# A change to a kernel

A Trainium2 kernel in raw Bass. Each change is traced through the code before it is run; then its result is given, and at the end why.

## The inputs

From the reference program:

~~~python
kernel_name = 'mk_gps_d1_gnn_r8_05a2e4'
~~~

The reference program's inputs, by name, type and shape:

~~~text
x: float32 [6250, 256]
src: int32 [106250]
dst: int32 [106250]
L0_gnn_W1: float32 [256, 256]
L0_gnn_b1: float32 [256]
L0_gnn_W2: float32 [256, 256]
L0_gnn_b2: float32 [256]
L0_gnn_a: float32 [1]
L0_mix_Wqkv: float32 [1536, 256]
L0_mix_Wout: float32 [256, 512]
L0_mix_bout: float32 [256]
L0_ffn_gamma: float32 [256]
L0_ffn_beta: float32 [256]
L0_ffn_Wr: float32 [256, 8]
L0_ffn_br: float32 [8]
L0_ffn_W1: float32 [8, 256, 512]
L0_ffn_b1: float32 [8, 512]
L0_ffn_W2: float32 [8, 512, 256]
L0_ffn_b2: float32 [8, 256]
~~~

## The kernel

This version passes the check below. Parts that the changes do not touch are left out, as marked.

~~~python
import concourse.bass as bass
from concourse import mybir
from contextlib import ExitStack
P = 128
class Chain:
    def __init__(self, engine, semaphore):
        self.engine, self.semaphore, self.count, self.step = engine, semaphore, 0, None
    def __call__(self, instruction):
        self.mark(instruction)
        self.wait()
    def mark(self, instruction):
        instruction.then_inc(self.semaphore, 1)
        self.count += 1
    def wait(self, but=0):
        self.engine.wait_ge(self.semaphore, self.count - but if self.step is None else self.step + (self.count - but))
    def enter(self, i, per_turn):
        self.step, self.per_turn, self.at_entry = i * per_turn, per_turn, self.count
    def leave(self, turns):
        assert self.count - self.at_entry == self.per_turn, (self.count - self.at_entry, self.per_turn)
        self.count, self.step = self.at_entry + self.per_turn * turns, None
def gps_layer(nc, x, src, dst, gnn_w1, gnn_b1, gnn_w2, gnn_b2, gnn_a, wqkv, wout, bout,
              gamma, beta, wr, br, ffn_w1, ffn_b1, ffn_w2, ffn_b2, out):
    f32, i32, f16 = mybir.dt.float32, mybir.dt.int32, mybir.dt.float16
# ... lines 24 to 26 left out
    ds = bass.ds
    N, F = x.shape
    E = src.shape[0]
    KT = F // P
    NB = -(-N // P)
    LAST = N - (NB - 1) * P
    COLS, REST = E // P, E % P
    U = 16
    EC = -(-(COLS + 1) // U) * U
    NC = -(-((E + NB * (P - 1)) // P) // U) * U
    HC = NC // 2
    NW = -(-NC // P)
    TURNS, SORT_TURNS = NC // U, EC // U
    SC_TURNS = 12
    SW = 64
    SC_FROM = 2 * SC_TURNS
    HE = EC // 2
# ... lines 44 to 47 left out
    IB = 4
    FC = F + 1
    RING = 16
    def width(p):
        return FC if p < 2 else F
    def banked(p):
        return 4 if p < 2 else 8
    def group(p):
        return 2 if p < 2 else 4
    SG = 4
    LEAD = 8
    OH = 8
# ... lines 60 to 68 left out
    NE, D, H = ffn_w1.shape
    HT = H // P
    G = 4
    FOLD = 16
    ER = 4
# ... lines 74 to 79 stand in the diff
    ctx = ExitStack()
    with ctx:
        def sb(name, shape, dt):
            return ctx.enter_context(nc.sbuf_tensor(name, shape, dt))
        def sem(name):
            return ctx.enter_context(nc.semaphore(name))
        def dram(name, shape, dt=f32):
            return nc.dram_tensor(name, shape, dt).ap()
        ctx.enter_context(nc.allow_non_contiguous_dma("the last column of edges"))
        PS = ctx.enter_context(nc.psum_tensor("PS", [P, 8, 512], f32))
        tables = [dram(f"table{p}", (NB * P, F)) for p in range(4)]
        blk_dram = [dram(f"blk_dram{o}", (P, NW), i32) for o in range(2)]
# ... lines 92 to 99 left out
        scattered_d = dram("scattered_d", (P * NC, 1), i32)
        skip_d = dram("skip_d", (NB * P, F))
        accs = [sb(f"acc{n}", [P, NB, FC], f32) for n in range(2)]
        REGION = 13000
        region = sb("region", [P, REGION], f32)
        gbuf = sb("gbuf", [P, U, FC], f32)
        ohg = sb("ohg", [P, U, P], f32)
# ... lines 107 to 113 stand in the diff
        iota_1 = sb("iota_1", [P, P], f16)
        iota_w = sb("iota_w", [P, NW], f32)
        lower = sb("lower", [P, P], f32)
        ones = sb("ones", [P, P], f32)
        ident = sb("ident", [P, P], f32)
        cen = sb("cen", [P, P], f32)
        z16 = sb("z16", [P, P], f16)
        inv = sb("inv", [P, 2, NB], f32)
        vecs = sb("vecs", [P, 3, F], f32)
        a_col = sb("a_col", [P, 1], f32)
        gmat = sb("gmat", [P, KT, F], f32)
        def carve(base, sizes):
            views, at = {}, 0
            for name, (shape, dt) in sizes.items():
# ... lines 128 to 132 left out
                if dt is not f32:
# ... lines 134 to 140 left out
            assert at <= base.shape[1], (at, base.shape)
            return views
        acc_flat = [a[:, :, :].rearrange("p b f -> p (b f)") for a in accs]
        gbuf_flat = gbuf[:, :, :].rearrange("p b f -> p (b f)")
        ohg_flat = ohg[:, :, :].rearrange("p b f -> p (b f)")
        ge = carve(ohg_flat, {"ge": ((NW, NB), f32)})["ge"]
        scattered = ohg_flat[:, NW * NB:NW * NB + NC].bitcast(i32)
        r = carve(region, {
            "edges": ((2, EC), i32), "key16": ((EC,), f16), "pos": ((EC,), f32), "chunk0": ((EC,), f32),
            "slot0": ((EC,), f32), "fa0": ((EC,), f32), "fb0": ((EC,), f32)})
        ring1 = carve(region, {"ohc": ((RING, NC), f16), "ohs": ((RING, P), f16), "ti": ((2, EC), i32),
                               "ohv": ((2 * RING, P), f16), "unp": ((NC,), i32)})
        at_ohv = RING * (NC + P) // 2 + 2 * EC
# ... lines 154 to 160 stand in the diff
        ohc, ohs = [ring0["ohc"], ring1["ohc"]], [ring0["ohs"], ring1["ohs"]]
        r.update(r1)
        edges, key16, pos, ti, row_of = (r[k] for k in ("edges", "key16", "pos", "ti", "row_of"))
        chunk_of = [r["chunk0"], r["chunk1"]]
        slot_of = [r["slot0"], r["slot1"]]
        field_a = [r["fa0"], r["fa1"]]
        field_b = [r["fb0"], r["fb1"]]
        ohv = r["ohv"].rearrange("p (k f) n -> p k f n", f=2)
        small = sb("small", [P, 8, SW], f32)
        nch, endc, first, mean_c, rstd_c, var_c, tmp_c = (small[:, k, :] for k in range(7))
        nega = small[:, 7, 0:1]
        stats7, mv7 = sb("stats7", [P, R7, 6], f32), sb("mv7", [P, R7, 2], f32)
        nch_i = sb("nch_i", [P, 2], i32)
        bw = sb("bw", [P, NW], f32)
        bw_i = sb("bw_i", [P, NW], i32)
        x_sb = acc_flat[1][:, 0:NB * F].rearrange("p (b f) -> p b f", f=F)
# ... lines 177 to 183 stand in the diff
            ln[k] for k in ("behind", "spread", "blocks_before", "blocks_upto", "nch_b"))
        mx = carve(region, {
            "wkv": ((KT, 2 * INNER), f32), "wq": ((PAIRS, F), f32), "woutT": ((PAIRS, F), f32),
# ... lines 187 to 192 left out
        fr = carve(region, {"w1": ((NE, KT, H), f32), "b2r": ((NE, F), f32), "w2g": ((KT, F), f32),
                            "gb": ((2, KT), f32), "wr": ((KT, NE), f32), "br": ((NE,), f32),
                            "skip": ((G, F), f32), "resid": ((G, F), f32)})
        fa_ = carve(acc_flat[0], {"w2": ((NE, HT, F), f32), "b1r": ((NE, H), f32), "shift": ((KT, P), f32)})
# ... lines 197 to 201 left out
        fs = sb("fs", [P, 800], f32)
        sm = carve(fs, {"inv": ((G,), f32), "stats": ((G, 6), f32), "mv": ((G, 2), f32), "rstd": ((5, G), f32), "nega": ((1,), f32),
                        "lg": ((G, NE), f32), "top": ((G, 8), f32), "topi": ((G, 8), u32),
                        "tv": ((2, NB), f32), "key": ((2, NB), f32), "pad": ((1,), f32),
                        "tok": ((NCE + ER,), i32), "dest": ((NCE,), i32), "wgt": ((NCE,), f32),
                        "eid": ((NCE + ER,), i32), "tokb": ((ER,), i32), "destb": ((ER,), i32)})
        fb_ = carve(ohg_flat, {"pos": ((NK,), f32), "run": ((NK,), f32), "oh": ((NK,), f32), "chunk": ((NK,), f32),
                               "slot": ((NK,), f32), "ti": ((2, NK), i32), "val": ((NK,), f32), "w": ((4, NB), f32),
                               "wt": ((2, NB), f32), "cnt": ((NE,), f32), "nch": ((NE,), f32), "nchi": ((2, NE), i32),
                               "endc": ((NE,), f32), "base": ((NE,), f32)})
        fc = carve(gbuf_flat, {"ohs": ((CE7, P), f32), "ohc": ((CE7, NCE), f32), "ohv": ((CE7, 2, NCE), f32)})
        fd = carve(gbuf_flat, {"iw": ((NCE + ER,), f32), "ge": ((NCE + ER, NE), f32), "ew": ((NCE + ER,), f32),
                               "dummy": ((NCE,), f32), "none": ((NCE,), f32), "a": ((NCE,), f32)})
        fe = carve(gbuf_flat, {"xg": ((ER, F), f32), "h": ((2, H), f32), "hT": ((2, H), f32), "y": ((ER, F), f32)})
        xT = carve(ohg_flat, {"xT": ((2, F), f32)})["xT"]
        yl = [gbuf_flat[:, n * 2 * G * F:(n + 1) * 2 * G * F].rearrange("p (b j f) -> p b j f", b=G, j=2) for n in range(2)]
        s_pad, s_const, s_raw = sem("s_pad"), sem("s_const"), sem("s_raw")
        s_edges, s_x, s_w, s_vec = sem("s_edges"), sem("s_x"), sem("s_w"), sem("s_vec")
        s_dve, s_pool = sem("s_dve"), sem("s_pool")
        s_bw = [sem(f"s_bw{o}") for o in range(2)]
        s_mask, s_hist, s_nch, s_first, s_carry, s_rank, s_put = [
            sem(n) for n in ("s_mask", "s_hist", "s_nch", "s_first", "s_carry", "s_rank", "s_put")]
        s_bwd, s_bwr = [[sem(f"{n}{o}") for o in range(2)] for n in ("s_bwd", "s_bwr")]
        s_oh, s_ohs, s_sorted, s_idx = [[sem(f"{n}{o}") for o in range(2)] for n in ("s_oh", "s_ohs", "s_sorted", "s_idx")]
        s_used = sem("s_used")
# ... lines 227 to 235 stand in the diff
        s_hz, s_hr = sem("s_hz"), sem("s_hr")
        s_wkv, s_wkvc, s_xtl, s_kv, s_sq, s_var, s_sdv, s_kn, s_dots = [
            sem(n) for n in ("s_wkv", "s_wkvc", "s_xtl", "s_kv", "s_sq", "s_var", "s_sdv", "s_kn", "s_dots")]
        s_dz, s_dcp, s_pp, s_ppc, s_gm, s_gmc = [sem(n) for n in ("s_dz", "s_dcp", "s_pp", "s_ppc", "s_gm", "s_gmc")]
        s_sl, s_mix, s_res, s_st = [sem(n) for n in ("s_sl", "s_mix", "s_res", "s_st")]
        s_wd, s_wl, s_settled = [sem(n) for n in ("s_wd", "s_wl", "s_settled")]
        s_fw = sem("s_fw")
        (s_gt, s_gtc, s_u, s_z, s_v1, s_d1, s_fold, s_shift, s_xf, s_xfd, s_xfree, s_xft, s_xftc, s_lg, s_lgc,
         s_ei, s_ed, s_ex, s_ecnt, s_etot, s_eoh, s_eohv, s_eused, s_eopen, s_esort, s_iw, s_ready,
         s_it, s_t1e, s_c1, s_up, s_b1, s_ge, s_t2, s_c2, s_dn, s_b2, s_scl, s_yfreed, s_add, s_od) = [sem(n) for n in (
# ... lines 246 to 248 left out
        s_fl = [sem(f"s_fl{n}") for n in range(2)]
        s_ys = [sem(f"s_ys{k}") for k in range(ER)]
# ... lines 251 to 257 stand in the diff
            j = k % banked(p)
            return PS[:, 4 + j, 0:FC] if p < 2 else PS[:, 4 + j // 2, (j % 2) * F:(j % 2 + 1) * F]
        def rows(d, b, n=1):
            return d[ds(b * P, n * P), :].rearrange("(b p) f -> p b f", p=P)
        def by_group(engine, first, second, third, link=None, links=0):
# ... lines 263 to 265 left out
            with engine.Fori(0, (NG - 2) // 2) as i:
                if link is not None:
                    link.enter(i, links)
# ... lines 269 to 272 left out
            if link is not None:
                link.leave((NG - 2) // 2)
# ... lines 275 to 280 left out
        def settle(engine):
            engine.sem_inc(s_settled, 1)
        block = ctx.enter_context(nc.Block())
        @block.sync
        def _(sp):
            sp.wait_ge(s_pad, 2)
            for n, e in enumerate((dst, src)):
                sp.dma_start(edges[:, n, 0:COLS], e[0:COLS * P].rearrange("(p c) -> p c", p=P)).then_inc(s_edges, 16)
# ... lines 289 to 292 left out
            sp.dma_start(ln["w1"], gnn_w1.rearrange("(k p) f -> p k f", p=P)).then_inc(s_w, 16)
# ... lines 294 to 305 left out
            sp.dma_start(scattered_d.rearrange("(p c) a -> p (c a)", c=NC), scattered).then_inc(s_emptied, 16)
            sp.wait_ge(s_wkvc, 2)
            sp.dma_start(wkv_d, ln["wkv"]).then_inc(s_wd, 16)
            sp.dma_start(wout_d, ln["woutT"]).then_inc(s_wd, 16)
            for b in range(NB + 2):
                if b < NB:
                    sp.wait_ge(s_xn, b + 1)
                    sp.dma_start(xn_d[b * P:(b + 1) * P, :], ln["xn"][:, b % R7, :]).then_inc(s_lnd[PART_OF[b % R7]], 16)
                if b >= 2:
                    sp.wait_ge(s_t1c, b - 1)
                    sp.dma_start(tables[0][(b - 2) * P:(b - 1) * P, :], ln["t1"][:, (b - 2) % R7, :]).then_inc(s_lnd[PART_OF[(b - 2) % R7]], 16)
                if b < NB:
                    sp.wait_ge(s_xtc, b + 1)
                    sp.dma_start(xt_d[b * P:(b + 1) * P, :], ln["xt"][:, b % R7, :]).then_inc(s_lnd[PART_OF[b % R7]], 16)
            chunk_blocks(1)
            for h in range(2):
                sp.wait_ge(s_sc[h], SC_TURNS * U * 16)
            sp.dma_start(scattered, scattered_d.rearrange("(p c) a -> p (c a)", c=NC)).then_inc(s_scattered, 16)
            def store_table(p):
                for n in range(NR7):
# ... lines 326 to 332 stand in the diff
            sp.dma_start(mx["wq"], wqkv[0:INNER, :].rearrange("(q p) c -> p q c", p=P)).then_inc(s_wl, 16)
            store_table(0)
            with sp.Fori(0, NB) as i:
                sp.wait_ge(s_kv, i + 1)
                settle(sp)
# ... lines 338 to 340 left out
            with sp.Fori(0, NB) as i:
# ... lines 342 to 345 left out
                settle(sp)
# ... lines 347 to 349 left out
                settle(sp)
# ... lines 351 to 353 left out
            sp.dma_start(fr["b2r"], ffn_b2.rearrange("(a e) f -> a e f", a=1).broadcast_to([P, NE, F])).then_inc(s_fw, 16)
# ... lines 355 to 357 left out
            sp.dma_start(fr["br"], br.unsqueeze(0).broadcast_to([P, NE])).then_inc(s_fw, 16)
            sp.wait_ge(s_tab, 48 * NR7)
            sp.dma_start(fa_["w2"], ffn_w2.rearrange("e (t p) f -> p e t f", p=P)).then_inc(s_fw, 16)
            sp.dma_start(fa_["b1r"], ffn_b1.rearrange("(a e) f -> a e f", a=1).broadcast_to([P, NE, H])).then_inc(s_fw, 16)
# ... lines 362 to 376 left out
            sp.sem_inc(s_yfreed, ER)
# ... lines 378 to 381 left out
            for k in range(ER):
                sp.wait_ge(s_g[k], XG0 + 16 * (NCE // ER + 1))
# ... lines 384 to 391 left out
        def _(pool):
            link = Chain(pool, s_pool)
            gp = nc.gpsimd
            gp.memset(edges, NB * P).then_inc(s_pad, 1)
            gp.memset(x_sb[:, NB - 1, :], 0.0).then_inc(s_pad, 1)
            gp.memset(scattered, 0).then_inc(s_empty, 1)
# ... lines 398 to 401 left out
            iota(iota_1[:, :], P, 1, 0).then_inc(s_const, 1)
            iota(iota_c[:, :], NC, 0, 0).then_inc(s_const, 1)
            iota(iota_w[:, :], NW, 0, NW).then_inc(s_const, 1)
            gp.memset(ones[:, :], 1.0).then_inc(s_const, 1)
            gp.memset(z16[:, :], 0.0).then_inc(s_const, 1)
# ... lines 407 to 412 left out
            link(gp.memset(behind[:, :], -1.0))
            gp.affine_select(out=behind[:, :], in_=behind[:, :], compare_op=ALU.is_ge, fill=0.0, base=0,
                             pattern=[[-1, P]], channel_multiplier=1).then_inc(s_const, 1)
            link(gp.memset(spread[:, :], 0.0))
            link(gp.memset(spread[:, NB - 1:NB], 1.0))
            gp.memset(spread[:, NB - 1 + HALF:NB + HALF], 1.0).then_inc(s_const, 1)
            link(gp.memset(blocks_before[:, 0:HALF], 1.0))
            link(gp.memset(blocks_before[:, HALF:P], 0.0))
            gp.affine_select(out=blocks_before[:, 0:HALF], in_=blocks_before[:, 0:HALF], compare_op=ALU.is_gt, fill=0.0, base=0,
                             pattern=[[1, HALF]], channel_multiplier=-1).then_inc(s_const, 1)
            link(gp.memset(blocks_upto[:, :], 1.0))
            gp.affine_select(out=blocks_upto[:, :], in_=blocks_upto[:, :], compare_op=ALU.is_ge, fill=0.0, base=0,
                             pattern=[[1, SW]], channel_multiplier=-1).then_inc(s_const, 1)
            link(gp.memset(row_of[:, :, :], 0.0))
            link(gp.affine_select(out=row_of[:, :, :], in_=row_of[:, :, :], compare_op=ALU.not_equal, fill=float(P), base=0,
                                  pattern=[[-1, NB], [0, P]], channel_multiplier=1))
            gp.affine_select(out=row_of[:, :, :], in_=row_of[:, :, :], compare_op=ALU.not_equal, fill=1.0, base=-HALF,
                             pattern=[[-1, NB], [0, P]], channel_multiplier=1).then_inc(s_const, 1)
            pool.wait_ge(s_const, 13)
            link(gp.tensor_copy(cen[:, :], ident[:, :]))
            for h in range(P // DH):
                q = cen[h * DH:(h + 1) * DH, h * DH:(h + 1) * DH]
                link(gp.tensor_scalar(q, q, -1.0 / DH, None, ALU.add))
            link(gp.memset(sm["pad"], 0.0))
            gp.affine_select(out=sm["pad"], in_=sm["pad"], compare_op=ALU.is_gt, fill=float(NE), base=LAST,
                             pattern=[[0, 1]], channel_multiplier=-1).then_inc(s_const, 1)
# ... lines 439 to 471 stand in the diff
                pool.wait_ge(s_lnd[n], NR7 * PART[n] * 48)
            pool.wait_ge(s_wd, 32)
# ... lines 474 to 476 left out
            pool.wait_ge(s_idx[1], 1)
# ... lines 478 to 487 left out
            gp.iota(fb_["val"], pattern=[[1, 2], [2 * P, NB]], base=1, channel_multiplier=2,
                    allow_small_or_imprecise_dtypes=True).then_inc(s_ei, 1)
            with pool.Fori(0, NK // CE7) as i:
                pool.wait_ge(s_eoh, i + 1)
                for f, v in enumerate((fb_["val"], fb_["wt"].rearrange("p j b -> p (j b)"))):
                    if f == 0:
                        gp.tensor_tensor(fc["ohv"][:, :, 0, :], fc["ohc"], v[:, ds(i * CE7, CE7)].unsqueeze(2).broadcast_to([P, CE7, NCE]), ALU.mult).then_inc(s_eohv, 1)
            pool.wait_ge(s_esort, 1)
            gp.iota(fd["iw"], pattern=[[1, NCE + ER]], base=0, channel_multiplier=0, allow_small_or_imprecise_dtypes=True).then_inc(s_iw, 1)
            gp.iota(fd["dummy"], pattern=[[P, NCE]], base=2 * NB * P + 1, channel_multiplier=1, allow_small_or_imprecise_dtypes=True).then_inc(s_iw, 1)
            def gather(k, count):
                pool.wait_ge(s_it, count)
                settle(pool)
                gp.indirect_dma_start(fe["xg"][:, k, :], None, xf_d, bass.IndirectOffsetOnAxis(sm["tokb"][:, k:k + 1], 0)).then_inc(s_g[k], 16)
# ... lines 502 to 505 left out
            with pool.Fori(0, NCE // ER) as i:
                for k in range(ER):
                    gather(k, i * ER + (ER + k + 1))
                    pool.wait_ge(s_scl, i * ER + (k + 1))
                    settle(pool)
                    gp.indirect_dma_start(ye_d, bass.IndirectOffsetOnAxis(sm["destb"][:, k:k + 1], 0), fe["y"][:, k, :], None).then_inc(s_ys[k], 16)
        @block.scalar
        def _(act):
# ... lines 514 to 517 left out
            A(ln["wkv"], PS[:, 0:4, :].rearrange("p a b -> p (a b)"), ACT.Copy).then_inc(s_wkvc, 1)
            A(ln["woutT"], PS[:, 4:6, :].rearrange("p a b -> p (a b)"), ACT.Copy).then_inc(s_wkvc, 1)
# ... lines 520 to 522 left out
            def normalized(b):
# ... lines 524 to 526 left out
                A(ln["xn"][:, b % R7, :], x_sb[:, b, :], ACT.Identity,
                  bias=mean_c[:, b:b + 1], scale=rstd_c[:, b:b + 1]).then_inc(s_xn, 1)
            normalized(0)
            for b in range(NB + 2):
                if b + 1 < NB:
                    normalized(b + 1)
                act.wait_ge(s_rank, NB + b + 1)
                if b >= 2:
                    A(ln["t1"][:, (b - 2) % R7, :], PS[:, 6 + b % 2, 0:F], ACT.Copy).then_inc(s_t1c, 1)
                if b < NB:
                    A(ln["xt"][:, b % R7, :], PS[:, 4 + b % 2, 0:F], ACT.Copy).then_inc(s_xtc, 1)
            def sort_column(o, i, k):
                c = i * U + k
# ... lines 540 to 569 stand in the diff
                    act.wait_ge(s_kv, i + 2)
                    A(mx["sq"].rearrange("p h d -> p (h d)"), PS[:, 0:2, :].rearrange("p a b -> p (a b)"), ACT.Square).then_inc(s_sq, 1)
# ... lines 572 to 579 stand in the diff
                    act.wait_ge(s_fin, NR7 + n - 1)
                a = accs[1][:, n * R7:(n + 1) * R7, 0:F]
                A(negative[n % 2], a, ACT.Relu, scale=-1.0)
# ... lines 583 to 588 left out
                    m = A(mx["dots"][s, q, s], PS[s, 2, q * P + h * DH:q * P + (h + 1) * DH], ACT.Copy)
            m.then_inc(s_dcp, 1)
            act.wait_ge(s_pp, 1)
# ... lines 592 to 611 stand in the diff
            def act_second(q, par, n):
                low = xh[par][:, 0:n, :]
                act.wait_ge(s_z, q + 1)
                act.wait_ge(s_xfree, q + 1)
                settle(act)
# ... lines 617 to 620 left out
                settle(act)
# ... lines 622 to 641 left out
            with act.Fori(0, NCE // ER) as i:
                for k in range(ER):
                    act.wait_ge(s_t2, i * ER + (k + 1))
# ... lines 645 to 647 left out
                    act.wait_ge(s_b2, i * ER + (k + 3))
                    A(fe["y"][:, k, :], fe["y"][:, k, :], ACT.Copy, scale=sm["wgt"][:, ds(i * ER + k, 1)]).then_inc(s_scl, 1)
# ... lines 650 to 657 left out
        def _(dve):
# ... lines 659 to 677 left out
            def block_mask(b):
                TS(ln["mask"][:, b % MR, :], key16, float(b), None, ALU.is_equal).then_inc(s_mask, 1)
            def histogram(o):
                for b in range(NB):
                    if b >= MR:
                        dve.wait_ge(s_hist, o * NH + (b - MR) // 2 + 1)
                    block_mask(b)
            def carries(o):
                dve.wait_ge(s_hist, (o + 1) * NH)
# ... lines 687 to 699 left out
                TS(ln["carry"], ti[:, 1, :], first[:, 0:1], None, ALU.add).then_inc(s_carry, 1)
            def put(o, b):
                dve.wait_ge(s_rank, o * NB + b + 1)
                if b:
                    dve.wait_ge(s_put, o * NB + b)
                settle(dve)
                V.copy_predicated(pos.rearrange("p (h c) -> p h c", h=2),
                                  ln["mask"][:, b % MR, :].bitcast(u16).rearrange("p (h c) -> p h c", h=2),
                                  PS[:, 2 * (b % 2):2 * (b % 2) + 2, 0:HE]).then_inc(s_put, 1)
# ... lines 709 to 722 left out
            def fields(o):
                key, other = edges[:, o, :], edges[:, 1 - o, :]
# ... lines 725 to 727 left out
                link(V.tensor_copy(chunk_of[o][:, 0:EC], ti[:, 1, :]))
                link(TS(ti[:, 1, :], ti[:, 0, :], P - 1, None, ALU.bitwise_and))
                link(V.tensor_copy(slot_of[o][:, 0:EC], ti[:, 1, :]))
                link(TS(ti[:, 0, :], other, 2, None, ALU.logical_shift_right))
# ... lines 732 to 741 stand in the diff
            keys(0)
            histogram(0)
# ... lines 744 to 746 left out
            c = slice(0, SC_FROM * U)
            link(STT(out=ln["place"], in0=slot_of[0][:, c], scalar=float(NC), in1=chunk_of[0][:, c], op0=ALU.mult, op1=ALU.add))
            STT(out=ln["edge"], in0=field_a[0][:, c], scalar=1024.0, in1=field_b[0][:, c], op0=ALU.mult, op1=ALU.add).then_inc(s_places, 1)
            chunk_numbers(0)
            dve.wait_ge(s_x, 32)
            with dve.Fori(0, NR7) as i:
                link.enter(i, 3)
# ... lines 754 to 756 left out
                settle(dve)
# ... lines 758 to 760 left out
                link(V.tensor_copy(ln["mv"][:, ds(i * R7, R7), :], mv7[:, :, :]))
            link.leave(NR7)
            TS(var_c[:, 0:NB], ln["mv"][:, :, 1], EPS, None, ALU.add).then_inc(s_stat, 1)
# ... lines 764 to 767 left out
            STT(out=mean_c[:, 0:NB], in0=ln["mv"][:, :, 0], scalar=-1.0, in1=rstd_c[:, 0:NB], op0=ALU.mult, op1=ALU.mult).then_inc(s_ln, 1)
            def sort_column(o, i, k):
                c = i * U + k
                if o == 0 and k % SG == 0:
                    dve.wait_ge(s_used, (i - SC_FROM) * (U // SG) + (k // SG + 1))
                TS(ohc[o][:, k % RING, :], iota_c[:, :], chunk_of[o][:, ds(c, 1)], None, ALU.is_equal)
                TS(ohs[o][:, k % RING, :], iota_h[:, :], slot_of[o][:, ds(c, 1)], None, ALU.is_equal).then_inc(s_oh[o], 1)
            def unpack(o):
                dve.wait_ge(s_sorted[o], 1)
                a, b = ti.rearrange("p a b -> p (a b)")[:, 0:NC], r["unp"]
                link(V.tensor_copy(a.rearrange("p (h c) -> p h c", h=2), PS[:, 0:2, 0:HC]))
                link(V.tensor_copy(b.rearrange("p (h c) -> p h c", h=2), PS[:, 2:4, 0:HC]))
                if o == 0:
                    dve.wait_ge(s_scattered, 16)
                    t = idx[o][:, 0:NC]
# ... lines 783 to 786 left out
                link(TS(idx[o][:, 0:NC], b, 255, None, ALU.bitwise_and))
                link(V.tensor_copy(dl[o][:, 0:NC], idx[o][:, 0:NC]))
                V.memset(idx[o][:, NC:NC + U], 0)
                link(V.memset(dl[o][:, NC:NC + U], 0.0))
                link(TS(a, a, 2, None, ALU.logical_shift_left))
                link(TS(b, b, 8, None, ALU.logical_shift_right))
                TT(idx[o][:, 0:NC], a, b, ALU.bitwise_or).then_inc(s_idx[o], 1)
# ... lines 794 to 797 left out
            dve.wait_ge(s_xn, NB)
            dve.wait_ge(s_xpad, 16)
# ... lines 800 to 806 stand in the diff
            def block_numbers(p, i):
                return nc.values_load_multi_w_load_instructions(
                    blk_row[p % 2][0:1, ds(i * U, U)], engines=(DVE,), min_val=0, max_val=NB - 1,
                    skip_runtime_bounds_check_because="computed on the chip as a minimum with NB - 1")[1]
            def add_chunk(p, i, k, block_of):
                if k % group(p) == 0:
                    dve.wait_ge(s_mm[p], i * (U // group(p)) + (k // group(p) + 1))
                dve.wait_ge(s_acc[p], i * U + (U + k))
                a = accs[p % 2][:, ds(block_of[k], 1), 0:width(p)].rearrange("p a f -> p (a f)")
                TT(a, a, chunk_sum(p, k), ALU.add).then_inc(s_acc[p], 1)
            def one_hots(p, i, h):
# ... lines 818 to 848 stand in the diff
                    link(TS(inv[:, p, :], accs[p][:, :, F], 1.0, None, ALU.max))
                    link(V.reciprocal(inv[:, p, :], inv[:, p, :]))
# ... lines 851 to 858 left out
            dve.wait_ge(s_bwr[0], 16)
            dve.wait_ge(s_bwr[1], 16)
# ... lines 861 to 867 stand in the diff
            def kv_body(i, k):
                ss = [mx["ss"][:, n, :] for n in range(4)]
# ... lines 870 to 878 left out
                if k == 15:
                    link.wait()
                    TT(mx["kv"], PS[:, 0:2, :].rearrange("p a (h d) -> p (a h) d", d=DH),
# ... lines 882 to 888 stand in the diff
            dve.wait_ge(s_dots, 1)
            link(TS(nega, a_col[:, 0:1], -1.0, None, ALU.mult))
# ... lines 891 to 903 left out
            def res_body(i, k):
                if k == 8:
                    dve.wait_ge(s_mix, i + 2)
                    dve.wait_ge(s_sl, i * 48 + 48)
                    link(TT(mx["rs"], mx["xb"], PS[:, 0, 0:F], ALU.add))
# ... lines 909 to 915 stand in the diff
            def fold_beta(i, k):
                if k == 8:
                    dve.wait_ge(s_fold, i - FOLD + 2)
                    b = fa_["b1r"][:, ds(i - FOLD, 1), :].rearrange("p a h -> p (a h)")
                    TT(b, b, PS[:, 0, :], ALU.add).then_inc(s_shift, 1)
            acc_pass(3, 0, FOLD)
# ... lines 922 to 927 left out
            TT(fr["br"], fr["br"], PS[:, 1, 0:NE], ALU.add).then_inc(s_shift, 1)
            acc_pass(3, FOLD, FOLD + NE, fold_beta)
            acc_pass(3, FOLD + NE, TURNS)
            dve.wait_ge(s_acc[3], NC + U)
# ... lines 932 to 1015 left out
            with dve.Fori(0, NK // CE7) as i:
# ... lines 1017 to 1020 left out
                TT(fc["ohc"], iota_c[:, 0:NCE].unsqueeze(1).broadcast_to([P, CE7, NCE]), wide(fb_["chunk"], NCE), ALU.is_equal).then_inc(s_eoh, 1)
# ... lines 1022 to 1038 left out
            TS(sm["eid"], fd["ew"], float(NE - 1), None, ALU.min).then_inc(s_ready, 1)
# ... lines 1040 to 1055 left out
            with dve.Fori(0, NCE // ER) as i:
                es = experts_of(i)
                for k in range(ER):
                    w_ = i * ER + k
                    dve.wait_ge(s_t1e, w_ + 1)
                    token_numbers(k, w_ + ER)
# ... lines 1062 to 1073 left out
        def _(pe):
            MM, TR = nc.tensor.matmul, nc.tensor.transpose
            pe.wait_ge(s_const, N_CONST)
            def signal(semaphore):
                pe.drain().then_inc(semaphore, 1)
            def histogram(o):
                for b in range(NB):
                    pe.wait_ge(s_mask, 2 * o * NB + b + 1)
                    for h in range(2):
# ... lines 1083 to 1089 stand in the diff
                MM(PS[:, 3, 0:NB], nch_b[:, :], blocks_upto[:, 0:NB], start=True, stop=True)
                signal(s_first)
                pe.wait_ge(s_carry, o + 1)
            def rank(o, b):
                pe.wait_ge(s_mask, (2 * o + 1) * NB + b + 1)
                if b >= 2:
                    pe.wait_ge(s_put, o * NB + b - 1)
# ... lines 1097 to 1108 stand in the diff
                for q in range(2 * PAIRS):
                    MM(PS[:, kt * 2 + q // PAIRS, (q % PAIRS) * P:(q % PAIRS + 1) * P],
                       raw["wkv"][:, q, kt * P:(kt + 1) * P], cen[:, :], start=True, stop=True)
# ... lines 1112 to 1115 left out
            signal(s_wkv)
# ... lines 1117 to 1120 left out
            for b in range(NB + 2):
                if b < NB:
                    pe.wait_ge(s_xn, b + 1)
# ... lines 1124 to 1130 stand in the diff
                        MM(PS[:, 6 + (b - 1) % 2, 0:F], ln["xt"][:, (b - 1) % R7, kt * P:(kt + 1) * P],
                           ln["w1"][:, kt, :], start=kt == 0, stop=kt == KT - 1)
            def open_sort(o):
                for f in range(2):
                    for h in range(2):
                        MM(PS[:, 2 * f + h, 0:HC], z16[:, :], iota_c[:, 0:HC], start=True, stop=False)
                if o == 0:
                    pe.sem_inc(s_used, RING // SG)
            def sort_column(o, i, k):
                pe.wait_ge(s_ohs[o], (i - sort_from[o]) * U + (k + 1))
                for f in range(2):
                    for h in range(2):
# ... lines 1143 to 1149 stand in the diff
                        MM(PS[:, 2 * f + h, 0:HC], z16[:, :], iota_c[:, 0:HC], start=False, stop=True)
# ... lines 1151 to 1180 stand in the diff
            close_sort(1)
            product_pass(0, SORT_TURNS, TURNS)
            def dots():
                kv = mx["kv"].rearrange("p h d -> p (h d)")
                for q in range(PAIRS):
                    MM(PS[:, 2, q * P:(q + 1) * P], kv[:, INNER + q * P:INNER + (q + 1) * P],
                       kv[:, q * P:(q + 1) * P], start=False, stop=False, skip_group_check=True)
            def kv_body(i, k):
                if k in (3, 5):
# ... lines 1190 to 1193 left out
                    for kt in range(KT):
                        MM(PS[:, h, :], mx["xt"][:, kt, :], mx["wkv"][:, kt, h * INNER:(h + 1) * INNER],
                           start=kt == 0, stop=kt == KT - 1)
                    if h == 1:
                        signal(s_kv)
                if k == 9:
                    dots()
            pe.wait_ge(s_idx[1], 1)
            pe.wait_ge(s_wl, 48)
            pe.sem_inc(s_kv, 1)
            MM(PS[:, 2, :], z16[:, :], iota_c[:, 0:512], start=True, stop=False, skip_group_check=True)
            product_pass(1, 0, NB, kv_body)
# ... lines 1206 to 1233 left out
            def fold_body(i, k):
                if k == 4:
                    pe.wait_ge(s_shift, i - FOLD + 3)
# ... lines 1237 to 1295 left out
            MM(PS[:, 0, 64:64 + NE], ones[:, :], fb_["cnt"], start=True, stop=True).then_inc(s_etot, 1)
# ... lines 1297 to 1306 left out
            MM(PS[:, 0, 0:2 * NCE], z16[:, :], iota_c[:, 0:2 * NCE], start=False, stop=True).then_inc(s_esort, 1)
# ... lines 1308 to 1311 left out
            def turn_x(k, count):
                pe.wait_ge(s_g[k % ER], XG0 + count)
# ... lines 1314 to 1360 left out
~~~

## The check

Each version is built for the chip and then run in the instruction-level simulator with its race detector on. The run must end, and the outputs must be finite and agree with the reference within bounds. A version can fail by a data race, a semaphore race, a deadlock, NaN or inf, wrong values, a read of memory that it has not written, or a refusal by the build. The simulator fills memory that was never written with NaN and refuses most reads of bytes that still belong to an earlier tile.

## Change 1, to the kernel above

~~~diff
--- before.py
+++ after.py
@@ -74,6 +74,7 @@
     NCE = -(-((2 * N + NE * (P - 1)) // P) // ER) * ER
     CE7 = 7
     NG = NB // G
+    assert U // IB == ER and OH % IB == 0
     assert NB % R7 == 0 and NB == NG * G + 1 and NG % 2 == 0 and SORT_TURNS % 2 == 0 and HC <= 512
     assert NB < SORT_TURNS and NB < TURNS and SC_FROM * U <= COLS
     assert NB < HALF and HE <= 512 and NC <= 2048
@@ -107,7 +108,6 @@
         idx = [sb(f"idx{o}", [P, NC + U], i32) for o in range(2)]
         dl = [sb(f"dl{o}", [P, NC + U], f16) for o in range(2)]
         blk_row = [sb(f"blk_row{o}", [1, P * NW], i32) for o in range(2)]
-        idxb = sb("idxb", [P, U], i32)
         iota_c = sb("iota_c", [P, NC], f16)
         iota_f = sb("iota_f", [P, P], f32)
         iota_h = sb("iota_h", [P, P], f16)
@@ -154,7 +154,7 @@
         r["row_of"] = region[:, at_ohv:at_ohv + NB * P // 2].bitcast(f16).rearrange("p (b n) -> p b n", n=P)
         for name in ("ti", "ohv", "unp"):
             r[name] = ring1[name]
-        EL = EC + LEAD
+        EL = EC
         r1 = carve(acc_flat[1], {"chunk1": ((EL,), f32), "slot1": ((EL,), f32), "fa1": ((EL,), f32),
                                  "fb1": ((EL,), f32)})
         ring0 = carve(acc_flat[1][:, 4 * EL:], {"ohc": ((RING, NC), f16), "ohs": ((RING, P), f16)})
@@ -177,7 +177,7 @@
         ln = carve(acc_flat[0], {
             "xn": ((R7, F), f32), "xt": ((R7, F), f32), "t1": ((R7, F), f32), "mv": ((NB, 2), f32),
             "w1": ((KT, F), f32), "wkv": ((KT * 2 * INNER,), f32), "woutT": ((PAIRS * F,), f32),
-            "place": ((SC_FROM * U,), i32), "edge": ((SC_FROM * U,), i32), "places": ((2, U), i32), "edges": ((2, U), i32),
+            "place": ((SC_FROM * U,), i32), "edge": ((SC_FROM * U,), i32),
             "mask": ((MR, EC), f16), "carry": ((EC,), f16), "behind": ((P,), f16), "spread": ((NB - 1 + P,), f16),
             "blocks_before": ((P,), f16), "blocks_upto": ((SW,), f16), "nch_b": ((P,), f16)})
         behind, spread, blocks_before, blocks_upto, nch_b = (
@@ -227,9 +227,8 @@
         s_stat, s_sd, s_ln, s_xn, s_xtc, s_t1c, s_xpad = [
             sem(n) for n in ("s_stat", "s_sd", "s_ln", "s_xn", "s_xtc", "s_t1c", "s_xpad")]
         s_lnd = [sem(f"s_lnd{n}") for n in range(3)]
-        s_g = [sem(f"s_g{k}") for k in range(U)]
-        s_idxb, s_ohg, s_mm, s_acc = [
-            [sem(f"{n}_{p}") for p in range(4)] for n in ("s_idxb", "s_ohg", "s_mm", "s_acc")]
+        s_g = [sem(f"s_g{k}") for k in range(U // IB)]
+        s_ohg, s_mm, s_acc = [[sem(f"{n}_{p}") for p in range(4)] for n in ("s_ohg", "s_mm", "s_acc")]
         s_zero, s_fin, s_tab = sem("s_zero"), sem("s_fin"), sem("s_tab")
         s_empty, s_emptied, s_places, s_scattered = [sem(n) for n in ("s_empty", "s_emptied", "s_places", "s_scattered")]
         s_sc = [sem(f"s_sc{h}") for h in range(2)]
@@ -251,7 +250,7 @@
         s_yl = [sem(f"s_yl{k}") for k in range(2)]
         sort_from = (SC_FROM, 0)
         N_CONST = 14
-        XG0 = 4 * TURNS * 16
+        XG0 = 4 * TURNS * IB * 16
         N_VEC = 4 * 16
         N_FW = 9 * 16
         def chunk_sum(p, k):
@@ -326,7 +325,7 @@
                     sp.wait_ge(s_fin, p * NR7 + n + 1)
                     sp.dma_start(rows(tables[p + 1], n * R7, R7), accs[p % 2][:, n * R7:(n + 1) * R7, 0:F]).then_inc(s_tab, 16)
             sp.wait_ge(s_idx[1], 1)
-            sp.wait_ge(s_ohs[1], EC + LEAD)
+            sp.wait_ge(s_ohs[1], EC)
             sp.wait_ge(s_wd, 32)
             sp.dma_start(mx["wkv"].rearrange("p a b -> p (a b)"), wkv_d).then_inc(s_wl, 16)
             sp.dma_start(mx["woutT"].rearrange("p a b -> p (a b)"), wout_d).then_inc(s_wl, 16)
@@ -439,33 +438,24 @@
             def memset_acc(p):
                 gp.memset(accs[p % 2][:, :, :], 0.0).then_inc(s_zero, 1)
             def gather_pass(p):
-                with pool.Fori(0, TURNS) as i:
-                    for k in range(U):
-                        if k % IB == 0:
-                            pool.wait_ge(s_idxb[p], i * (U // IB) + (k // IB + 1))
-                            pool.wait_ge(s_acc[p], i * U + (k + IB))
-                            settle(pool)
-                        gp.indirect_dma_start(gbuf[:, k, 0:F], None, tables[p],
-                                              bass.IndirectOffsetOnAxis(idxb[:, k:k + 1], 0)).then_inc(s_g[k], 16)
-            def scatter(h, c):
-                link(gp.tensor_copy(ln["places"][:, h, :], ln["place"][:, ds(c, U)]))
-                link(gp.tensor_copy(ln["edges"][:, h, :], ln["edge"][:, ds(c, U)]))
-                settle(pool)
-                for k in range(U):
-                    gp.indirect_dma_start(scattered_d, bass.IndirectOffsetOnAxis(ln["places"][:, h, k:k + 1], 0),
-                                          ln["edges"][:, h, k:k + 1], None).then_inc(s_sc[h], 16)
+                pool.wait_ge(s_idx[p % 2], 1)
+                for c in range(NC):
+                    pool.wait_ge(s_acc[p], c + 1)
+                    gp.indirect_dma_start(gbuf[:, c % U, 0:F], None, tables[p],
+                                          bass.IndirectOffsetOnAxis(idx[p % 2][:, c:c + 1], 0)).then_inc(s_g[c % U // IB], 16)
+            def scatter(i, h):
+                if i:
+                    pool.wait_ge(s_sc[h], i * (U * 16))
+                for c in range((2 * i + h) * U, (2 * i + h + 1) * U):
+                    gp.indirect_dma_start(scattered_d, bass.IndirectOffsetOnAxis(ln["place"][:, c:c + 1], 0),
+                                          ln["edge"][:, c:c + 1], None).then_inc(s_sc[h], 16)
             pool.wait_ge(s_wkvc, 2)
             gp.memset(gbuf[:, :, F:FC], 1.0).then_inc(s_zero, 1)
             pool.wait_ge(s_emptied, 16)
             pool.wait_ge(s_places, 1)
-            for h in range(2):
-                scatter(h, h * U)
-            with pool.Fori(1, SC_TURNS) as i:
-                link.enter(i - 1, 4)
+            for i in range(SC_TURNS):
                 for h in range(2):
-                    pool.wait_ge(s_sc[h], i * (U * 16))
-                    scatter(h, i * 2 * U + h * U)
-            link.leave(SC_TURNS - 1)
+                    scatter(i, h)
             for h in range(2):
                 pool.wait_ge(s_sc[h], SC_TURNS * U * 16)
             for n in range(3):
@@ -540,30 +530,20 @@
                 act.wait_ge(s_oh[o], (i - sort_from[o]) * U + (k + 1))
                 A(ohv[:, k % RING, 0, :], ohs[o][:, k % RING, :], ACT.Copy, scale=field_a[o][:, ds(c, 1)])
                 A(ohv[:, k % RING, 1, :], ohs[o][:, k % RING, :], ACT.Copy, scale=field_b[o][:, ds(c, 1)]).then_inc(s_ohs[o], 1)
-            with act.Fori(SC_FROM, SORT_TURNS) as i:
+            for i in range(SC_FROM, SORT_TURNS):
                 for k in range(U):
                     sort_column(0, i, k)
-            def row_numbers(p, i, h):
-                act.wait_ge(s_acc[p], i * U + (IB * h + IB))
-                nc.scalar.copy(idxb[:, IB * h:IB * h + IB], idx[p % 2][:, ds(i * U + IB * h, IB)]).then_inc(s_idxb[p], 1)
-            def idx_pass(p, start, end, body=None):
-                if start == 0:
-                    if p:
-                        act.wait_ge(s_idxb[p - 1], (U // IB) * TURNS + 1)
-                    row_numbers(p, 0, 0)
-                with act.Fori(start, end) as i:
+            def turns(start, end, body):
+                for i in range(start, end):
                     for k in range(U):
-                        if k < U // IB - 1:
-                            row_numbers(p, i, k + 1)
-                        if k == IB:
-                            row_numbers(p, i + 1, 0)
-                        if body is not None:
-                            body(i, k)
+                        body(i, k)
             act.wait_ge(s_idx[0], 1)
             for c in range(LEAD):
                 sort_column(1, 0, c)
-            idx_pass(0, 0, SORT_TURNS, lambda i, k: sort_column(1, i, k + LEAD))
-            idx_pass(0, SORT_TURNS, TURNS)
+            def next_column(i, k):
+                if i * U + k + LEAD < EC:
+                    sort_column(1, i, k + LEAD)
+            turns(0, SORT_TURNS, next_column)
             act.wait_ge(s_fin, NR7)
             def with_kv(i, k):
                 if k == 7:
@@ -572,8 +552,7 @@
                 if k == 10:
                     act.wait_ge(s_var, i + 1)
                     A(mx["ss"][:, 1, :], mx["ss"][:, 0, :], ACT.Sqrt).then_inc(s_sdv, 1)
-            idx_pass(1, 0, NB, with_kv)
-            idx_pass(1, NB, TURNS)
+            turns(0, NB, with_kv)
             for n in range(NR7):
                 act.wait_ge(s_hz, n + 1)
                 if n >= 2:
@@ -592,20 +571,16 @@
             A(mx["pp"].rearrange("p a b -> p (a b)"), PS[:, 0:2, :].rearrange("p a b -> p (a b)"), ACT.Copy).then_inc(s_ppc, 1)
             act.wait_ge(s_gm, 1)
             A(gmat[:, :, :].rearrange("p a b -> p (a b)"), PS[:, 3, :], ACT.Copy, scale=1.0 / N).then_inc(s_gmc, 1)
-            idx_pass(2, 0, TURNS)
             def fold_gamma(i, k):
                 if k == 12:
                     act.wait_ge(s_fold, i - FOLD + 2)
-                    settle(act)
                     for kt in range(KT):
                         w = fr["w1"][:, ds(i - FOLD, 1), kt, :].rearrange("p a h -> p (a h)")
                         A(w, w, ACT.Copy, scale=fr["gb"][:, 0, kt:kt + 1])
-            idx_pass(3, 0, FOLD)
             act.wait_ge(s_fold, 1)
             for kt in range(KT):
                 A(fr["wr"][:, kt, :], fr["wr"][:, kt, :], ACT.Copy, scale=fr["gb"][:, 0, kt:kt + 1])
-            idx_pass(3, FOLD, FOLD + NE, fold_gamma)
-            idx_pass(3, FOLD + NE, TURNS)
+            turns(FOLD, FOLD + NE, fold_gamma)
             def act_first(q, par, n):
                 act.wait_ge(s_gt, q + 1)
                 A(fg["gT"][:, :, 0:n * P], PS[:, 0:2, 0:n * P], ACT.Copy).then_inc(s_gtc, 1)
@@ -732,10 +707,6 @@
                 link(V.tensor_copy(field_a[o][:, 0:EC], ti[:, 0, :]))
                 link(TS(ti[:, 0, :], other, 3, 8, ALU.bitwise_and, ALU.logical_shift_left))
                 link(TS(ti[:, 1, :], key, P - 1, None, ALU.bitwise_and))
-                if o:
-                    for v in (chunk_of[o], slot_of[o], field_a[o], field_b[o]):
-                        m = V.memset(v[:, EC:EL], 0.0)
-                    link(m)
                 link(STT(out=field_b[o][:, 0:EC], in0=ti[:, 1, :], scalar=1.0, in1=ti[:, 0, :], op0=ALU.add, op1=ALU.add))
             dve.wait_ge(s_edges, 64)
             dve.wait_ge(s_const, N_CONST)
@@ -800,7 +771,7 @@
             fields(1)
             dve.wait_ge(s_bwd[0], 16)
             chunk_numbers(1)
-            with dve.Fori(SC_FROM, SORT_TURNS) as i:
+            for i in range(SC_FROM, SORT_TURNS):
                 for k in range(U):
                     sort_column(0, i, k)
             unpack(0)
@@ -818,31 +789,29 @@
                 TT(ohg[:, 8 * h:8 * h + 8, :], iota_1[:, :].unsqueeze(1).broadcast_to([P, 8, P]),
                    dl[p % 2][:, ds(i * U + 8 * h, 8)].unsqueeze(2).broadcast_to([P, 8, P]), ALU.is_equal).then_inc(s_ohg[p], 1)
             def one_hot(p, i, k):
-                TS(ohg[:, k % U, :], iota_1[:, :], dl[p % 2][:, ds(i * U + k, 1)], None, ALU.is_equal).then_inc(s_ohg[p], 1)
-            def acc_pass(p, start, end, body=None, links=0):
+                m = TS(ohg[:, k % U, :], iota_1[:, :], dl[p % 2][:, i * U + k:i * U + k + 1], None, ALU.is_equal)
+                if k % IB == IB - 1:
+                    m.then_inc(s_ohg[p], 1)
+            def acc_pass(p, start, end, body=None):
                 if start == 0:
                     if p == 0:
                         one_hots(p, 0, 0)
                     else:
-                        dve.wait_ge(s_ohg[p - 1], 2 * TURNS + 1 if p == 1 else NC + OH)
+                        dve.wait_ge(s_ohg[p - 1], 2 * TURNS if p == 1 else NC // IB)
                         for k in range(OH):
                             one_hot(p, 0, k)
-                with dve.Fori(start, end) as i:
-                    if links:
-                        link.enter(i - start if start else i, links)
+                for i in range(start, end):
                     block_of = block_numbers(p, i)
                     for k in range(U):
                         if body is not None:
                             body(i, k)
-                        if p:
+                        if p and i * U + k + OH < NC:
                             one_hot(p, i, k + OH)
-                        elif k == 1:
+                        if p == 0 and k == 1:
                             one_hots(p, i, 1)
-                        elif k == 9:
+                        if p == 0 and k == 9 and i + 1 < TURNS:
                             one_hots(p, i + 1, 0)
                         add_chunk(p, i, k, block_of)
-                if links:
-                    link.leave(end - start)
             def inverse(p):
                 dve.wait_ge(s_acc[p], NC + U)
                 if p < 2:
@@ -861,7 +830,10 @@
             dve.wait_ge(s_zero, 2)
             for c in range(LEAD):
                 sort_column(1, 0, c)
-            acc_pass(0, 0, SORT_TURNS, lambda i, k: sort_column(1, i, k + LEAD))
+            def next_column(i, k):
+                if i * U + k + LEAD < EC:
+                    sort_column(1, i, k + LEAD)
+            acc_pass(0, 0, SORT_TURNS, next_column)
             acc_pass(0, SORT_TURNS, TURNS)
             unpack(1)
             finish_mean(0)
@@ -882,7 +854,7 @@
                        ss[2].unsqueeze(2).broadcast_to([P, 2 * HEADS, DH]), ALU.mult).then_inc(s_kn, 1)
             V.memset(mx["kv"], 0.0).then_inc(s_kn, 1)
             dve.wait_ge(s_zero, 3)
-            acc_pass(1, 0, NB, kv_body, links=6)
+            acc_pass(1, 0, NB, kv_body)
             acc_pass(1, NB, TURNS)
             inverse(1)
             dve.wait_ge(s_vec, N_VEC)
@@ -909,7 +881,7 @@
                     link(TT(mx["rs"], mx["rs"], vecs[:, 1, :], ALU.add))
                     TT(mx["sk"], mx["xnb"], vecs[:, 2, :], ALU.add).then_inc(s_res, 1)
             dve.wait_ge(s_zero, 4)
-            acc_pass(2, 0, NB, res_body, links=2)
+            acc_pass(2, 0, NB, res_body)
             acc_pass(2, NB, TURNS)
             finish_mean(2)
             dve.wait_ge(s_zero, 5)
@@ -1083,7 +1055,7 @@
                         m = MM(PS[:, h, 0:HE], spread[:, NB - 1 - b:NB - 1 - b + P], ln["mask"][:, b % MR, h * HE:(h + 1) * HE],
                                start=b == 0, stop=b == NB - 1)
                     if b % 2 or b == NB - 1:
-                        signal(s_hist)
+                        m.then_inc(s_hist, 1)
             def first_chunks(o):
                 pe.wait_ge(s_nch, o + 1)
                 MM(PS[:, 2, 0:NB], blocks_before[:, :], nch_b[:, 0:NB], start=True, stop=True)
@@ -1097,12 +1069,12 @@
                 for h in range(2):
                     bank = PS[:, 2 * (b % 2) + h, 0:HE]
                     MM(bank, behind[:, :], ln["mask"][:, b % MR, h * HE:(h + 1) * HE], start=True, stop=False)
-                    MM(bank, row_of[:, b, :], ln["carry"][:, h * HE:(h + 1) * HE], start=False, stop=True)
+                    m = MM(bank, row_of[:, b, :], ln["carry"][:, h * HE:(h + 1) * HE], start=False, stop=True)
+                m.then_inc(s_rank, 1)
             histogram(0)
             first_chunks(0)
             for b in range(NB):
                 rank(0, b)
-                signal(s_rank)
             pe.wait_ge(s_put, NB)
             pe.wait_ge(s_raw, 32)
             for kt in range(KT):
@@ -1124,7 +1096,8 @@
                     for kt in range(KT):
                         TR(PS[:, 4 + b % 2, kt * P:(kt + 1) * P], ln["xn"][:, b % R7, kt * P:(kt + 1) * P], ident[:, :])
                     rank(1, b)
-                signal(s_rank)
+                else:
+                    signal(s_rank)
                 if 1 <= b <= NB:
                     pe.wait_ge(s_xtc, b)
                     for kt in range(KT):
@@ -1143,7 +1116,7 @@
                         m = MM(PS[:, 2 * f + h, 0:HC], ohv[:, k % RING, f, :], ohc[o][:, k % RING, h * HC:(h + 1) * HC],
                                start=False, stop=False)
                 if o == 0 and k % SG == SG - 1:
-                    signal(s_used)
+                    m.then_inc(s_used, 1)
             def close_sort(o):
                 for f in range(2):
                     for h in range(2):
@@ -1151,30 +1124,31 @@
                 signal(s_sorted[o])
             pe.wait_ge(s_put, 2 * NB)
             open_sort(0)
-            with pe.Fori(SC_FROM, SORT_TURNS) as i:
+            for i in range(SC_FROM, SORT_TURNS):
                 for k in range(U):
                     sort_column(0, i, k)
             close_sort(0)
             def product_pass(p, start, end, body=None, columns=False):
                 if start == 0:
                     pe.sem_inc(s_acc[p], U)
-                with pe.Fori(start, end) as i:
+                for i in range(start, end):
                     for k in range(U):
-                        if p:
-                            pe.wait_ge(s_ohg[p], i * U + (k + 1))
-                        elif k % 8 == 0:
+                        if p == 0 and k % 8 == 0:
                             pe.wait_ge(s_ohg[p], i * 2 + (k // 8 + 1))
-                        pe.wait_ge(s_g[k], (i + (p * TURNS + 1)) * 16)
+                        if p and k % IB == 0:
+                            pe.wait_ge(s_ohg[p], i * (U // IB) + (k // IB + 1))
+                        if k % IB == 0:
+                            pe.wait_ge(s_g[k // IB], (i + (p * TURNS + 1)) * (IB * 16))
                         if k % group(p) == 0:
                             pe.wait_ge(s_acc[p], i * U + (U + k + group(p) - banked(p)))
-                        MM(chunk_sum(p, k), ohg[:, k, :], gbuf[:, k, 0:width(p)], start=True, stop=True)
+                        m = MM(chunk_sum(p, k), ohg[:, k, :], gbuf[:, k, 0:width(p)], start=True, stop=True)
+                        if k % group(p) == group(p) - 1:
+                            m.then_inc(s_mm[p], 1)
                         if body is not None:
                             body(i, k)
-                        if k % group(p) == group(p) - 1:
-                            signal(s_mm[p])
-                            if columns:
-                                for c in range(k + 1 - group(p), k + 1):
-                                    sort_column(1, i, c)
+                        if columns and k % group(p) == group(p) - 1:
+                            for c in range(k + 1 - group(p), k + 1):
+                                sort_column(1, i, c)
             pe.wait_ge(s_idx[0], 1)
             open_sort(1)
             product_pass(0, 0, SORT_TURNS, columns=True)
~~~

### Trace

**Step 1. Hunks in order.**
- Assert `U // IB == ER and OH % IB == 0` added.
- `idxb` dropped.
- `EL = EC`, so `chunk1`..`fb1` shrink and `ring0` moves down 32 columns.
- `ln["places"]` and `ln["edges"]` dropped.
- `s_g` falls from 16 to 4 semaphores; `s_idxb` dropped; `XG0` times `IB`.
- SP waits `s_ohs[1] >= EC`.
- `gather_pass` and `scatter` unrolled, reading `idx` and `ln["place"]` directly, with no `settle`.
- ACT: `row_numbers` gone, loops unrolled, the last columns guarded, one `settle` removed.
- DVE: padding memsets gone; `one_hot` increments once per 4; loops unrolled; `link.enter`/`leave` removed.
- PE: `s_hist`, `s_rank`, `s_used`, `s_mm` move from drains to matmuls; `s_g` and, for p ≥ 1, `s_ohg` waits per 4 chunks.

**Step 2. Can four gathers on one `s_g` satisfy a wait early?** Gather c waits `s_acc[p] >= c + 1`; PE gives 16 at the start and DVE one per added chunk. Group 0 of turn 0 (c = 0..3) posts 4·16 = 64, and PE waits (0+1)·64. Gather 16, next on that semaphore, needs `s_acc >= 17`, so chunk 0 was added. Its matmul followed the wait for 64. Middle turn 20: gather 320 needs 321, so chunk 304 was added, after the wait for turn 19. At every wait exactly the awaited total has been issued, so the skill page's warning on DMAs sharing a semaphore ("DMA: Bandwidth & Descriptors") does not apply. Pass 1 starts at `TURNS`·64 and waits (TURNS+1)·64. The end value is 4·TURNS·64 = `XG0`, and the FFN uses `s_g[k]` for k < 4, which the new assert ties together.

**Step 3. gbuf reuse.** Gather c writes slot c % 16; chunk c − 16 must have been multiplied, and the wait says it was also added. Between passes the `s_tab` waits sit in left-out lines, unchanged. In order.

**Step 4. Who writes the offsets?** `idx[o][:, 0:NC]` comes from the TT ending in `.then_inc(s_idx[o], 1)`; Pool waits `s_idx[p % 2] >= 1`. Columns stop at NC − 1. `ln["place"]` is written under `link(...)`, so it has completed before `edge` increments `s_places`; Pool waits for 1. Last scatter: i = 11, h = 1 covers columns 368..383 of `SC_FROM * U` = 384. Turn i waits `s_sc[h] >= i*256`, all of it issued. The later waits for the full count stand before Pool continues. Both offset operands keep the [P, 1] i32 form.

**Step 5. Does removing `settle` remove an order?** It only increments `s_settled`, which no printed line waits on. The data waits `s_acc`, `s_places` and `s_fold` remain directly before the instructions. The Trainium skill does not say what else it could serve; a residual risk.

**Step 6. `s_ohg` counts.** For p = 0: `one_hots(0,0,0)` gives 1, k = 1 gives 2, k = 9 gives 3. PE waits 1 at k = 0, 2 at k = 8, 3 at turn 1. The last turn skips the surplus, for a total of 2·TURNS, which pass 1 waits for. For p ≥ 1: eight initial one-hots give 2, then c + 8 with residue 3 increments; total NC/4, matching `NC // IB`. PE at group c needs one-hot c + 3, made by DVE at chunk c − 5, whose preceding adds reach c − 6. For p ≥ 2, the group c−8..c−5 is multiplied before PE reaches c. No cycle. Are the three unmarked one-hots complete? VectorE is strict FIFO, so the fourth one's completion follows theirs.

**Step 7. ohg overwrites.** One-hot c + 8 replaces c − 8; DVE has already added c − 1. At k = 1 of pass 0, slots 8..15 are rewritten after `s_mm` for chunks 0 and 1 of the turn, later on PE than the old readers. In pass 0 at k = 9, slots 0..7 are free since group 8,9 is done.

**Step 8. `s_mm` on the matmul, before the body.** Matmuls complete in program order (Trainium skill, "TensorE: Matmul & The Clock Gate"), so earlier reads are covered. What about body work at the group's last k? `dots()` at k = 9 now falls after increment 5. DVE rewrites `mx["kv"]` at k = 15, after waiting for increment 8 at k = 14. That increment belongs to matmul 15, behind `dots`. `s_kv` keeps its drain. PSUM groups: for p ≥ 2 four chunks fill two whole banks, and DVE reads only after all four.

**Step 9. Other PE increments.** `s_hist`: `m` is the last matmul of b; NH increments as before. `s_rank`: NB from phase 0, NB from `rank(1, b)`, two drains for b = NB, NB + 1. ACT's wait NB + b + 1 at b = 2 needs the product of block 0, issued in iteration 1 before `rank(1, 2)`; covered. `s_used`: starts at 4, column 16 wants 5, raised by the matmul of column 3.

**Step 10. Second sort.** Eight lead columns plus those with c + 8 < EC make EC one-hots, and EC in `s_ohs[1]`. PE's last wait is EC and so is SP's. Nothing reads `chunk1` beyond EC, so the absent memsets leave no NaN read. Ring slot c + 8 replaces c − 8; with c − 1 added, PE sorts are complete to at least c − 4. ACT's `ohv` write waits `s_oh[1]`, hence the same point. ACT needs no pace from `row_numbers`.

**Step 11. ACT running ahead in passes 1 to 3.** `sq` is rewritten only after the wait on `s_var` of the prior turn, so DVE has read it. `act.wait_ge(s_fin, NR7)` protects the region. After pass 1, `s_hz` holds it back. The gamma folds wait on `s_fold`; PE's lines raising it are left out and cannot be traced.

**Step 12. `link` without `enter`.** `step` is None, so each wait uses the running count, one increment per mark, correct for a flat program. DVE accumulator adds still wait `s_acc[p]` at U + c, covering same-engine read after write.

**Step 13. Registers.** `block_numbers` now loads 16 values per unrolled turn, in hundreds rather than a few places. Whether the builder recycles them is not printed. The values are dead after their turn.

**Step 14. Weighing.** No printed line gives a fault. The riskiest new access is Pool's direct read of `idx[p % 2][:, c:c + 1]` with four gathers per semaphore, closed by `pool.wait_ge(s_idx[p % 2], 1)` and `pool.wait_ge(s_acc[p], c + 1)`. What remains is register use and the dropped `settle`. The forecast is a pass.

Verdict before the run: it passes the check (chance of passing: 77 in 100).

### Result

The version passed the check. It also gave the right result on a Trainium2 chip.

## Why change 1 passed

A near version failed with a data race:

~~~text
RaceCondition: Single-core race (core 0)
WRITE(acc1) without proper synchronization with prior op READ(acc1) which is Activation instruction #2713, but this WRITE is only synchronized with Activation instructions through #2712.
Prior Instruction I-20146 : ACT Activation wait:S[s_oh1]>=833 out=[dt.float16@region_set+19456:[[26000, 128], [1, 128]]] in=[dt.float16@region_set+14080:[[26000, 128], [1, 128]], 0, dt.float32@acc1_set+2512:[[12593, 128], [1, 1]], 0] func=ActivationFunctionType.Copy 
Current Instruction I-5398 :  PL Memset wait:S[s_idx1]>=1 out=[dt.float32@acc1_set:[[12593, 128], [1, 12593]]] mode=Const constant=0  update:S[s_zero]++1
~~~

From that version to this one (the hunks that bear on the fault; 3 others are left out):

~~~diff
--- before.py
+++ after.py
@@ -155,5 +155,5 @@
         for name in ("ti", "ohv", "unp"):
             r[name] = ring1[name]
-        EL = EC + LEAD
+        EL = EC
         r1 = carve(acc_flat[1], {"chunk1": ((EL,), f32), "slot1": ((EL,), f32), "fa1": ((EL,), f32),
                                  "fb1": ((EL,), f32)})
@@ -326,5 +326,5 @@
                     sp.dma_start(rows(tables[p + 1], n * R7, R7), accs[p % 2][:, n * R7:(n + 1) * R7, 0:F]).then_inc(s_tab, 16)
             sp.wait_ge(s_idx[1], 1)
-            sp.wait_ge(s_ohs[1], EC + LEAD)
+            sp.wait_ge(s_ohs[1], EC)
             sp.wait_ge(s_wd, 32)
             sp.dma_start(mx["wkv"].rearrange("p a b -> p (a b)"), wkv_d).then_inc(s_wl, 16)
@@ -541,5 +541,8 @@
             for c in range(LEAD):
                 sort_column(1, 0, c)
-            turns(0, SORT_TURNS, lambda i, k: sort_column(1, i, k + LEAD))
+            def next_column(i, k):
+                if i * U + k + LEAD < EC:
+                    sort_column(1, i, k + LEAD)
+            turns(0, SORT_TURNS, next_column)
             act.wait_ge(s_fin, NR7)
             def with_kv(i, k):
@@ -832,5 +831,8 @@
             for c in range(LEAD):
                 sort_column(1, 0, c)
-            acc_pass(0, 0, SORT_TURNS, lambda i, k: sort_column(1, i, k + LEAD))
+            def next_column(i, k):
+                if i * U + k + LEAD < EC:
+                    sort_column(1, i, k + LEAD)
+            acc_pass(0, 0, SORT_TURNS, next_column)
             acc_pass(0, SORT_TURNS, TURNS)
             unpack(1)
~~~

The fragile place is the end of the second sort. `acc1` holds `chunk1`, `slot1`, `fa1` and `fb1`, and Pool later clears all of it. Its memset in the message waits only for `S[s_idx1]>=1`. DVE raises that in `unpack(1)` after PE's `close_sort(1)`, and PE's last column waits for `s_ohs[1]` at EC. So the chain covers exactly EC columns of ACT.

The near version's lambda ran LEAD = 8 more. Its `EL` was EC + 8. With EC = 832 `fa1` starts at 2·840 = 1680, and 1680 + 832 = 2512, the offset in the message; the wait for 833 is that of column 832, the first surplus one. The memset was ordered through instruction #2712 only, and #2713 is this read.

`if i * U + k + LEAD < EC:` ends ACT's columns at 831, so every read is inside the chain. The rule comes from the message: a write needs an ordering with each earlier read, even one whose result nobody uses.

The kernel before the change also ran the surplus columns. There ACT issued `row_numbers` for later turns after them, and Pool's `gather_pass(0)` waited for those `s_idxb` increments, which likely ordered the clear; the place of its call is left out.

The trace in hindsight. The forecast was right. Step 10 decided the tail: it counted EC one-hots and EC increments of `s_ohs[1]`, matching PE's last wait. It did not follow the chain on to Pool's clear of `acc1` through `s_idx[1]`, which is where the near version broke, so the reason is only partly given. Step 3 rested on left-out `s_tab` waits, and step 11 on left-out PE lines that raise `s_fold`. The run settles two open doubts for this build: the removed `settle` calls (step 5) and the registers of the unrolled `block_numbers` (step 13) did no harm.

To carry over. When a removed hand-off between engines also ordered surplus look-ahead iterations, count the last reads on the engine running ahead against the exact semaphore value behind the next overwrite of that buffer, even if their results are unused.
